# A change to a kernel

A Trainium2 kernel in raw Bass. Each change is traced through the code before it is run; then its result is given, and at the end why.

## The inputs

The reference program's inputs, by name, type and shape:

~~~text
L0_attn_x: float32 [16, 256, 128]
L0_attn_Wq: float32 [128, 128]
L0_attn_Wk: float32 [128, 128]
L0_attn_Wv: float32 [128, 128]
L0_attn_Wo: float32 [128, 128]
L0_ffn_Wr: float32 [8, 128]
L0_ffn_A: float32 [8, 64, 128]
L0_ffn_Bw: float32 [8, 128, 64]
L1_attn_Wq: float32 [128, 128]
L1_attn_Wk: float32 [128, 128]
L1_attn_Wv: float32 [128, 256]
L1_attn_Wg: float32 [128, 256]
L1_attn_Wo: float32 [256, 128]
L1_attn_gn_weight: float32 [64]
L1_ffn_Wqkv: float32 [6, 128, 3072]
L1_ffn_q_scale: float32 [6, 64]
L1_ffn_k_scale: float32 [6, 64]
L1_ffn_Wo: float32 [6, 1024, 128]
L1_ffn_ln_g: float32 [6, 128]
L1_ffn_ln_b: float32 [6, 128]
L1_ffn_W1: float32 [6, 128, 682]
L1_ffn_b1: float32 [6, 682]
L1_ffn_W2: float32 [6, 341, 128]
L1_ffn_b2: float32 [6, 128]
~~~

## The kernel

This version passes the check below. Parts that the changes do not touch are left out, as marked.

~~~python
from contextlib import ExitStack
import numpy as np
import concourse.bass as bass
from concourse import mybir
F32 = mybir.dt.float32
BF16 = mybir.dt.bfloat16
ALU = mybir.AluOpType
ACT = mybir.ActivationFunctionType
AX = mybir.AxisListType.X
P = 128
B, T, D = 16, 256, 128
PAD = 40
TILES = T // P
NEG = -1e30
EPS = 1e-5
CH = 512
NCH = B * T // CH
BEHIND = 2
PER = CH // T
# ... lines 20 to 23 left out
RH, RK, RV = 4, 32, 64
DEPTH, WH, WD, WIN = 6, 16, 64, 32
INNER = WH * WD
HALF = 8
STEPS = TILES * (WH // HALF)
NPAIR = HALF // 2
NWIN = P // WIN
MLP = 341
MC, MG = 114, 3
# ... lines 33 to 38 left out
r_weighted r_scaled r_kmasked
r_gated r_turned r_took r_wo r_added r_ready
w_shifted0 w_shifted1 w_fused w_fused_taken0 w_fused_taken1 w_qk w_q_squared w_k_squared w_k_rotated w_q_rotated w_sums w_guarded
# ... lines 42 to 48 stand in the diff
def scoped(phase):
    def run(nc, sem, *args):
        with ExitStack() as stack:
            phase(nc, sem, lambda name, shape: stack.enter_context(nc.sbuf_tensor(name, shape, F32)), *args)
    return run
def program(nc, h, out):
    def sb(name, shape):
        return nc.alloc_sbuf_tensor(name, shape, F32)
    sems = {}
    def sem(name):
        if name not in sems:
            sems[name] = nc.alloc_semaphore(name)
        return sems[name]
# ... lines 62 to 68 stand in the diff
    banks = nc.alloc_psum_tensor("banks", [P, 8, 512], F32)
    a_w = sb("a_w", [P, 4, P])
    a_hm = sb("a_hm", [P, 4])
# ... lines 72 to 85 left out
    w_qk = sb("w_qk", [P, 2 * INNER])
    w_v = sb("w_v", [P, WH // 2, P])
    w_o = sb("w_o", [P, WH // 2, P])
    w_base = sb("w_base", [P, 2 * TILES, 2 * WD])
    w_scl = sb("w_scl", [P, 2 * WD])
    w_tab = sb("w_tab", [P, 2 * TILES, 2 * WD])
    w_mask = sb("w_mask", [P, TILES, 2, P])
    m_w1 = sb("m_w1", [P, 2 * MG, MC])
    m_w2 = sb("m_w2", [MC, MG, P])
    m_col = sb("m_col", [P, 3 + 2 * MG])
    loaded = sem("loaded")
    n_loads = [0]
    with nc.Block() as block:
        @block.sync
        def _(sp):
            def load(dst, src):
# ... lines 102 to 116 left out
            sp.sem_inc(sem("m_residual"), NCH)
            sp.wait_ge(loaded, 16 * n_loads[0])
        @block.vector
        def _(dve):
# ... lines 121 to 123 left out
            nc.vector.memset(eps_col[:], EPS)
    layer_norm(nc, sem, 0, xT, norm, logv, mean_w, eps_col, banks)
    head_attention(nc, sem, xT, norm, banks, ident, a_w, a_hm, a_mask)
    layer_norm(nc, sem, 1, xT, norm, logv, mean_w, eps_col, banks)
    experts(nc, sem, xT, norm, banks, ident, e_wr, e_a, e_b, e_spread, e_before)
    layer_norm(nc, sem, 2, xT, norm, logv, mean_w, eps_col, banks)
    retention(nc, sem, xT, norm, logv, banks, ident, eps_col, r_w, r_wv, r_wg, r_wo, r_gn, r_tab, r_decay, r_hm)
    layer_norm(nc, sem, 3, xT, norm, logv, mean_w, eps_col, banks)
    kept = sb("kept", [P, B, T])
    moved = sem("moved")
# ... lines 134 to 140 stand in the diff
        def _(act):
            for b in range(0, B, PER):
# ... lines 143 to 150 stand in the diff
        def _(dve):
            for b in range(0, B, PER):
                nc.vector.tensor_tensor(kept[:, b:b + PER, :], kept[:, b:b + PER, :], xT[:, b:b + PER, PAD:PAD + T],
                                        ALU.add).then_inc(summed, 1)
        @block.sync
        def _(sp):
            for b in range(0, B, PER):
                sp.wait_ge(summed, b // PER + 1)
                sp.dma_start(out[:, b:b + PER, :], kept[:, b:b + PER, :]).then_inc(stored, 16)
            sp.wait_ge(stored, 16 * (B // PER))
def layer_norm(nc, sem, turn, xT, norm, logv, mean_w, eps_col, banks):
    mean_in, centred = sem("ln_mean"), sem("ln_centred")
    squared, var_in, logged = sem("ln_squared"), sem("ln_var"), sem("ln_logged")
    inverse, scaled = sem("ln_inverse"), sem("ln_scaled")
    done = NCH * turn
# ... lines 166 to 171 left out
    with nc.Block() as block:
        @block.tensor
        def _(pe):
            def variance(c):
                pe.wait_ge(squared, passed(done + c + 1))
                nc.tensor.matmul(banks[:, c, :], mean_w[:], chunk(logv, c), start=True, stop=True).then_inc(var_in, 1)
# ... lines 178 to 207 left out
def head_attention(nc, sem, sb, xT, norm, banks, ident, w, head_mask, mask):
# ... lines 209 to 222 left out
    S = {n: sem("a_" + n) for n in (
        "cleared xcopy proj qmasked vproj vtaken scored masked copied maxed centred0 centred1 exped turned "
        "taken valued logged inverse odone wo_done added").split()}
# ... lines 226 to 242 left out
    with nc.Block() as block:
# ... lines 244 to 249 left out
                pool.sem_inc(sem("gate"), 1)
# ... lines 251 to 268 left out
        def _(pe):
# ... lines 270 to 277 left out
                pe.sem_inc(sem("gate"), 1)
# ... lines 279 to 282 left out
            def iteration(j, k, b, n, live, more):
# ... lines 284 to 295 left out
                if live(0):
# ... lines 297 to 300 left out
                    pe.sem_inc(sem("gate"), 1)
                    for t in range(TILES):
                        for s in range(4):
                            rows = slice(32 * s, 32 * s + 32)
# ... lines 305 to 310 left out
                    pe.sem_inc(sem("gate"), 1)
                    if live(3):
                        pe.wait_ge(S["taken"], passed(n(3) * 3))
                        pe.sem_inc(sem("gate"), 1)
                    turn(0)
                    turn(1)
                if live(3):
# ... lines 318 to 322 left out
                        pe.sem_inc(sem("gate"), 1)
                        nc.tensor.matmul(banks[:, 6 + k3, :], zeros[:, 0:64].bitcast(BF16), zeros[:].bitcast(BF16),
                                         start=True, stop=False)
                    pe.sem_inc(sem("gate"), 1)
                    for t in range(TILES):
                        for add_up in range(2):
                            for s in range(4):
                                cols = slice(32 * j3, 32 * j3 + 32)
                                stationary = ones[:, cols] if add_up else v[k3][:, t, s, cols]
                                lo = T * add_up + P * t
# ... lines 333 to 339 left out
                    pe.sem_inc(sem("gate"), 1)
# ... lines 341 to 345 left out
                    pe.sem_inc(sem("gate"), 1)
# ... lines 347 to 353 left out
        def _(dve):
# ... lines 355 to 358 left out
            def add(b, k):
                dve.wait_ge(S["wo_done"], passed(b + 1))
                rows = xT[:, bass.ds(b, 1), PAD:PAD + T].rearrange("p b t -> p (b t)")
# ... lines 362 to 395 left out
        def _(act):
            nc.scalar.preload_act_table_set("natural_log_exp_and_others")
            def take_queries_keys(b, k):
                act.wait_ge(S["proj"], passed(b + 1))
                nc.scalar.activation(kT[k][:], banks[:, 7 - k, T:2 * T], ACT.Copy)
                for r in range(ROUNDS):
                    last = nc.scalar.activation(qm[k][:, r, :], banks[:, 7 - k, 0:T], ACT.Copy,
                                                scale=head_mask[:, r:r + 1])
# ... lines 404 to 410 left out
            def invert(b, k):
                act.wait_ge(S["valued"], passed(b * ROUNDS))
                nc.scalar.activation(rtotal[:], banks[:, 6 + k, T:2 * T], ACT.Ln).then_inc(S["logged"], 1)
                act.wait_ge(S["logged"], passed(b))
                nc.scalar.activation(rtotal[:], rtotal[:], ACT.Exp, scale=-1.0).then_inc(S["inverse"], 1)
# ... lines 416 to 450 left out
def experts(nc, sem, sb, xT, norm, banks, ident, wr, ea, eb, spread, before):
# ... lines 452 to 464 left out
    gated, mixed, made, applied, added = (sem("e_gated"), sem("e_mixed"), sem("e_made"), sem("e_applied"),
                                          sem("e_added"))
    steps = [0]
    with nc.Block() as block:
# ... lines 469 to 495 left out
        def _(dve):
# ... lines 497 to 520 left out
            with dve.Fori(0, B // 2) as i:
# ... lines 522 to 531 left out
                for k in range(2):
                    b = i * 2 + k
                    dve.wait_ge(applied, passed(b + 1))
                    rows = xT[:, bass.ds(b, 1), PAD:PAD + T].rearrange("p b t -> p (b t)")
# ... lines 536 to 541 left out
def retention(nc, sem, sb, xT, norm, spare, banks, ident, eps_col, w, wv, wg, wo, gn, tab, decay, head_mask):
# ... lines 543 to 553 left out
    power = sb("r_power", [P, TILES * RH])
# ... lines 555 to 557 left out
    squared, sums, ssum, inv = sem("r_squared"), sem("r_sums"), sem("r_ssum"), sem("r_inv")
    weighted, scaled = sem("r_weighted"), sem("r_scaled")
    gated, turned, took, wo_done, added = sem("r_gated"), sem("r_turned"), sem("r_took"), sem("r_wo"), sem("r_added")
    ready, kmasked = sem("r_ready"), sem("r_kmasked")
# ... lines 562 to 569 left out
    with nc.Block() as block:
# ... lines 571 to 577 left out
                    pool.sem_inc(sem("gate"), 1)
# ... lines 579 to 656 left out
        def _(dve):
            def iteration(i, k, live):
# ... lines 659 to 695 left out
                if live(2):
                    dve.wait_ge(wo_done, passed(i - 1))
                    rows = xT[:, bass.ds(i - 2, 1), PAD:PAD + T].rearrange("p b t -> p (b t)")
# ... lines 699 to 701 left out
        def _(act):
            def iteration(i, k, live):
                if live(0):
# ... lines 705 to 709 left out
                    nc.scalar.activation(v[k][:].rearrange("p t n -> p (t n)"), banks[:, 2, :], ACT.Copy)\
                        .then_inc(vgtaken, 1)
                if live(1):
                    act.wait_ge(summed, passed(i))
                    act.wait_ge(ssum, passed(i - 1))
                    nc.scalar.activation(osq[:].rearrange("p h d -> p (h d)"), banks[:, 7, :], ACT.Square)\
                        .then_inc(squared, 1)
                if live(2):
                    act.wait_ge(turned, passed(i - 1))
# ... lines 719 to 726 stand in the diff
    wvo = sb("w_vo", [P, WH, P])
    sq = sb("w_sq", [P, 2, HALF, WD])
    t1 = [sb(f"w_t1{i}", [P, 2 * HALF * WD]) for i in range(2)]
# ... lines 730 to 735 left out
    us = [sb(f"w_us{j}", [P, NWIN, 2, P]) for j in range(STEPS)]
# ... lines 737 to 744 left out
    def slot(buf, i, rows=P):
        return buf[0:rows, i * CH:(i + 1) * CH]
# ... lines 747 to 763 stand in the diff
        def one(j, seq, live, last=False):
            iteration(j, seq, lambda lag: layer * N + seq * STEPS + (j - lag + 1), live, last)
        for j in range(STEPS):
            one(j, 0, lambda lag: lag <= j)
        with eng.Fori(1, B - 1) as seq:
            for j in range(STEPS):
                one(j, seq, lambda lag: True)
        for j in range(STEPS):
# ... lines 772 to 788 left out
    with nc.Block() as block:
        @block.sync
        def _(sp):
            with sp.Fori(0, DEPTH) as layer:
                sp.wait_ge(M["residual"], finished(layer, 0))
                sp.sem_inc(sem("gate"), 1)
                sp.wait_ge(S["u_made"], passed(layer * N * 2 + N))
                sp.sem_inc(sem("gate"), 1)
                for dst, name in ((w1, "m_w1"), (w2, "m_w2"), (col, "m_col")):
                    sp.dma_start(dst[:], h[name][bass.ds(layer, 1)].squeeze(0)).then_inc(S["mlp_weights"], 16)
                sp.wait_ge(S["u_made"], passed((layer + 1) * N * 2))
                sp.sem_inc(sem("gate"), 1)
                sp.wait_ge(S["tabled"], passed(layer + 1))
                sp.sem_inc(sem("gate"), 1)
                sp.wait_ge(M["residual"], finished(layer, 2))
                sp.sem_inc(sem("gate"), 1)
                load_window_weights(sp, S["weights"], h, (layer + 1) % DEPTH, wqk, wv, wo, scl)
        @block.gpsimd
        def _(pool):
# ... lines 808 to 819 stand in the diff
                        nc.gpsimd.tensor_copy(xm[k][rows, :].rearrange("p (b t) -> p b t", b=PER),
                                              xT[rows, bass.ds(c * PER, PER), PAD - back:PAD - back + T])\
# ... lines 822 to 827 stand in the diff
                        pool.wait_ge(S[name], passed(n(0) * 2))
                        v1 = t1[j % 2][:, i * C:(i + 1) * C].rearrange("p (h s d) -> p h s d", s=2, d=WD // 2)
                        v2 = t2[j % 2][:, i * C:(i + 1) * C].rearrange("p (h s d) -> p h s d", s=2, d=WD // 2)
                        nc.gpsimd.tensor_tensor(v1, v1, v2[:, :, ::-1, :], ALU.add).then_inc(S["added"], 1)
                    if live(0):
                        add(1, "k_rotated")
                    if live(2) and j2 < 2:
# ... lines 835 to 837 left out
                        pool.sem_inc(sem("gate"), 1)
                        nc.gpsimd.tensor_copy(edge[j2][:], us[j2][:, NWIN - 1]).then_inc(S["edged"], 1)
                    if live(0):
                        add(0, "q_rotated")
                        pool.wait_ge(S["rnorm"], passed(n(0)))
                        pool.wait_ge(S["added"], passed(n(0) * 2))
                        for i in range(2):
                            v1 = t1[j % 2][:, i * C:(i + 1) * C].rearrange("p (h d) -> p h d", d=WD)
                            nc.gpsimd.tensor_tensor(v1, v1, rn[j % 2][:, i * HALF:(i + 1) * HALF].unsqueeze(2)
                                                    .broadcast_to([P, HALF, WD]), ALU.mult).then_inc(S["normed"], 1)
                    if live(2):
                        pool.wait_ge(S["inverse"], passed(n(2)))
# ... lines 850 to 859 stand in the diff
        def _(pe):
            def fuse(turn, part):
                for par in range(2):
                    if part == 1:
                        pe.wait_ge(S["fused_taken0"], passed(turn * 2 + par + 1))
                        pe.sem_inc(sem("gate"), 1)
                    rows = slice(64 * par, 64 * par + 64)
                    for g in range(NPAIR):
                        last = nc.tensor.matmul(fused_bank(par)[:, g], wv[rows, part * NPAIR + g, :],
                                                wo[rows, part * NPAIR + g, :], start=True, stop=True)
# ... lines 870 to 891 stand in the diff
                        pe.wait_ge(M["normed"], passed(done + c + 1))
                    if not early:
                        pe.wait_ge(M["made"], passed((done + c) * MG + m - 1))
                    pe.sem_inc(sem("gate"), 1)
                    for vg in range(2):
                        last = nc.tensor.matmul(banks[0:MC, pair[vg], :], w1[:, 2 * m + vg, :], nm[k],
                                                start=True, stop=True)
# ... lines 899 to 906 stand in the diff
                        last = nc.tensor.matmul(banks[:, DOWN[k], :], w2[:, m, :], hid[k][m],
                                                start=(m == 0), stop=(m == MG - 1))
                    last.then_inc(M["down"], 1)
                def iteration(j, seq, n, live, final):
                    t, hh = j // 2, j % 2
                    j1, j3 = (j - 1) % STEPS, (j - 3) % STEPS
                    x = xs[t]
                    tail = not live(0)
                    def project(i):
                        nc.tensor.matmul(banks[:, i, :], x[:], wqk[:, i * INNER + hh * C:i * INNER + (hh + 1) * C],
                                         start=True, stop=True).then_inc(S["qk"], 1)
                    def turn(i):
                        pe.wait_ge(S["normed"], passed((n(1) - 1) * 2 + i + 1))
                        pe.sem_inc(sem("gate"), 1)
                        for g in range(NPAIR):
                            lo = i * C + g * P
# ... lines 923 to 925 left out
                    def values(a):
                        if live(1) or a:
                            pe.wait_ge(S["u_taken"], passed((n(0) - 1) * 2 + a))
                        pe.sem_inc(sem("gate"), 1)
                        for w in (2 * a, 2 * a + 1):
                            lo = (w - 2 * a) * 2 * P
# ... lines 932 to 942 left out
                        pe.sem_inc(sem("gate"), 1)
# ... lines 944 to 954 left out
                            pe.wait_ge(S["residual"], passed(tiles(layer, j, seq, 4)))
                        elif hv == 0:
                            pe.wait_ge(M["residual"], finished(layer, 0))
                        pe.sem_inc(sem("gate"), 1)
# ... lines 959 to 975 left out
                    def scores():
# ... lines 977 to 980 left out
                        pe.sem_inc(sem("gate"), 1)
                        tk, hk = j1 // 2, j1 % 2
                        for par in range(2):
                            rows = slice(64 * par, 64 * par + 64)
                            bank = banks[:, 5 + par, 0:2 * P].rearrange("p (a g r) -> p g a r", a=2, r=WIN)
                            for g in range(NPAIR):
                                for w in range(NWIN):
                                    lo = tk * P + WIN * w
# ... lines 989 to 994 left out
                    if live(0):
# ... lines 996 to 1000 left out
                        if hh == 0:
                            pe.wait_ge(S[f"shifted{t}"], passed((layer * (B + 1 - t) + seq) * 2 + 2))
                        pe.sem_inc(sem("gate"), 1)
                        project(1)
                    if tail and j == 1:
                        pe.wait_ge(S["mlp_weights"], layer * 48 + 48)
                        pe.wait_ge(S["u_taken"], passed((layer + 1) * N * 2))
                        up(0, 0, 0, True)
                    if live(1):
                        if live(4):
                            pe.wait_ge(S["p_taken"], passed(n(4)))
                        elif not live(2):
                            pe.wait_ge(M["residual"], finished(layer, 0))
                        turn(0)
                    if live(0):
                        if live(1):
# ... lines 1017 to 1024 stand in the diff
                        pe.wait_ge(S["y_taken"], passed(tiles(layer, j, seq, 4)))
                        pe.sem_inc(sem("gate"), 1)
                        nc.tensor.transpose(banks[:, 7, P:2 * P], ysb[:], ident[:]).then_inc(S["y_turned"], 1)
# ... lines 1028 to 1043 stand in the diff
                        apply_probabilities()
                    if tail and j == 1:
                        pe.wait_ge(S["centred"], passed((layer + 1) * N * 2))
# ... lines 1047 to 1057 stand in the diff
                up(NCH - 1, 1, 1)
                pe.wait_ge(S["weights"], layer * 64 + 128)
                pe.sem_inc(sem("gate"), 1)
                fuse(layer + 1, 0)
                up(NCH - 1, 1, 2)
                down(NCH - 2, 0)
                fuse(layer + 1, 1)
                down(NCH - 1, 1)
# ... lines 1066 to 1071 left out
        def _(dve):
            def tables():
                nc.vector.tensor_tensor(tab[:], base[:], scl[:].unsqueeze(1).broadcast_to([P, 2 * TILES, 2 * WD]),
                                        ALU.mult).then_inc(S["tabled"], 1)
            def take_fused(turn):
                for par in range(2):
                    dve.wait_ge(S["fused"], passed(turn * 4 + 2 + par + 1))
# ... lines 1079 to 1090 stand in the diff
                                                   scalar=b1(m, 0), in1=gel[m], op0=ALU.add, op1=ALU.mult)\
                        .then_inc(M["made"], 1)
                def add_chunk(c, k):
                    dve.wait_ge(M["down"], passed(done + c + 1))
                    rows = xT[:, bass.ds(c * PER, PER), PAD:PAD + T]
                    nc.vector.scalar_tensor_tensor(
                        out=rows, in0=banks[:, DOWN[k], :].rearrange("p (b t) -> p b t", b=PER),
                        scalar=col[:, 2:3], in1=rows, op0=ALU.add, op1=ALU.add).then_inc(M["residual"], 1)
                def iteration(j, seq, n, live, final):
                    t, j2 = j // 2, (j - 2) % STEPS
                    tail = not live(0)
# ... lines 1102 to 1108 left out
                    if live(2):
                        dve.wait_ge(S["scored"], passed(n(2)))
                        score = banks[:, 5:7, 0:2 * P].rearrange("p b (a n) -> p b a n", a=2)
                        nc.vector.tensor_tensor(score, score, mask[:, j2 // 2].unsqueeze(1).broadcast_to([P, 2, 2, P]),
                                                ALU.add).then_inc(S["masked"], 1)
# ... lines 1114 to 1120 left out
                        for par in range(2):
                            nc.vector.tensor_tensor(
                                pr[j2 % 2][:, :, par * NPAIR:(par + 1) * NPAIR].rearrange("p a g r -> p g a r"),
                                heads[:, par], mx[j2 % 2][:, par * NPAIR:(par + 1) * NPAIR].unsqueeze(2).unsqueeze(3)
                                .broadcast_to([P, NPAIR, 2, WIN]), ALU.subtract).then_inc(S["centred"], 1)
                    if live(0):
                        dve.wait_ge(S["k_squared"], passed(n(0)))
                        if live(2):
                            dve.wait_ge(S["turned"], passed(n(2) * 2))
# ... lines 1130 to 1137 stand in the diff
                        rows = xT[:, bass.ds(seq - 1, 1), lo:lo + P].rearrange("p b t -> p (b t)")
                        nc.vector.tensor_tensor(rows, rows, banks[:, 7, P:2 * P], ALU.add).then_inc(S["residual"], 1)
                    if live(0):
                        nc.vector.tensor_reduce(ss[j % 2][:], sq[:].rearrange("p a h d -> p (a h) d"), AX, ALU.add)\
                            .then_inc(S["sums"], 1)
                    if live(2):
# ... lines 1144 to 1153 stand in the diff
                        hidden(0, 0, 2)
# ... lines 1155 to 1162 stand in the diff
                pairs(dve, chunk)
                hidden(NCH - 1, 1, 0)
                hidden(NCH - 1, 1, 1)
                hidden(NCH - 1, 1, 2)
                add_chunk(NCH - 2, 0)
# ... lines 1168 to 1170 left out
                add_chunk(NCH - 1, 1)
# ... lines 1172 to 1177 left out
        def _(act):
            def take_fused(turn):
                for par in range(2):
                    act.wait_ge(S["fused"], passed(turn * 4 + par + 1))
                    nc.scalar.activation(fused_weights(par, 0), fused_bank(par), ACT.Copy).then_inc(S["fused_taken0"], 1)
# ... lines 1183 to 1198 stand in the diff
                        act.wait_ge(M["made"], passed((done + c - 1) * MG + m + 1))
                    nc.scalar.activation(gel[m], banks[0:MC, UP[(k + m) % 2][1], :], ACT.Gelu, bias=b1(m, 1))\
                        .then_inc(M["gelued"], 1)
                def shift(t, seq):
                    src = xT[:, bass.ds(seq, 1), :].rearrange("p b t -> p (b t)")
                    lo = PAD + t * P
# ... lines 1205 to 1216 stand in the diff
                    def values(a):
                        act.wait_ge(S["u_made"], passed((n(0) - 1) * 2 + a + 1))
                        if a == 1 and j < 2 and live(4):
                            act.wait_ge(S["edged"], passed(layer * 2 * B + seq * 2 + j - 1))
                        nc.scalar.activation(us[j][:, 2 * a:2 * a + 2].rearrange("p w a n -> p (w a n)"),
                                             banks[:, 2, :], ACT.Copy).then_inc(S["u_taken"], 1)
# ... lines 1223 to 1236 left out
                    def take_keys():
                        hk, lo = j1 % 2, WIN + (j1 // 2) * P
                        act.wait_ge(S["turned"], passed(n(1) * 2))
                        nc.scalar.activation(kT[:, hk * NPAIR:(hk + 1) * NPAIR, lo:lo + P],
                                             banks[:, 4, :].rearrange("p (g k) -> p g k", k=P), ACT.Copy)\
                            .then_inc(S["k_turned"], 1)
                    def take_probabilities():
                        act.wait_ge(S["p_turned"], passed(n(3)))
                        nc.scalar.activation(prT[:].rearrange("p g q -> p (g q)"), banks[:, 3, :], ACT.Copy)\
                            .then_inc(S["p_taken"], 1)
                    def exponential():
# ... lines 1248 to 1270 stand in the diff
                        act.wait_ge(S["guarded"], passed(n(0)))
                        nc.scalar.activation(lg[:], lg[:], ACT.Ln, scale=65536.0, bias=floor[:, 1:2])\
                            .then_inc(S["logged"], 1)
                        act.wait_ge(S["logged"], passed(n(0)))
                        nc.scalar.activation(rn[j % 2][:], lg[:], ACT.Exp, scale=-0.5).then_inc(S["rnorm"], 1)
                    if live(2):
                        act.wait_ge(S["totalled"], passed(n(2)))
                        nc.scalar.activation(tot[j2 % 2][:], tot[j2 % 2][:], ACT.Ln).then_inc(S["total_logged"], 1)
                        act.wait_ge(S["total_logged"], passed(n(2)))
                        nc.scalar.activation(rl[j2 % 2][:], tot[j2 % 2][:], ACT.Exp, scale=-1.0).then_inc(S["inverse"], 1)
                    if live(0) and j % 2 == 0:
                        if live(1):
                            act.wait_ge(S["u_made"], passed(n(1) * 2))
                        if live(STEPS):
                            act.wait_ge(M["residual"], finished(layer, 0))
                        if j == 0:
# ... lines 1287 to 1306 stand in the diff
                        gelu(0, 0, 2, True)
                act.wait_ge(S["ready"], passed(3))
                act.wait_ge(M["residual"], passed(layer * NCH + 1))
# ... lines 1310 to 1320 stand in the diff
                take_fused(layer + 1)
                gelu(NCH - 1, 1, 2)
# ... lines 1323 to 1325 left out
def load_window_weights(sp, weights, h, layer, wqk, wv, wo, scl):
    def of(name):
        return h[name][bass.ds(layer, 1)] if not isinstance(layer, int) else h[name][layer:layer + 1]
    sp.dma_start(wqk[:], of("w_qk").squeeze(0)).then_inc(weights, 16)
    sp.dma_start(wv[:], of("w_v").squeeze(0)).then_inc(weights, 16)
    sp.dma_start(wo[:], of("w_o").squeeze(0)).then_inc(weights, 16)
    sp.dma_start(scl[:], of("w_scl").broadcast_to([P, 2 * WD])).then_inc(weights, 16)
def arranged(x, **w):
# ... lines 1334 to 1356 left out
    both = np.stack([cos, sin], 1)
# ... lines 1358 to 1366 left out
    power = ((pos - T // 2) / f(WIN // 2)).astype(f)
    scale = ((half + f(0.4 * WD)) / f(1.4 * WD)).astype(f)[None] ** power[:, None]
    cos, sin = np.cos(ang), np.sin(ang)
    tab = np.stack([np.stack([np.concatenate([cos * m, cos * m], 1) for m in (scale * f(8 * 256), 256 / scale)], 1),
# ... lines 1371 to 1386 left out
    t["m_w1"] = groups(h["L1_ffn_W1"])
    w2 = h["L1_ffn_W2"]
    w2 = np.concatenate([w2, np.zeros((DEPTH, MG * MC - MLP, D), w2.dtype)], 1)
# ... lines 1390 to 1405 left out
~~~

## The check

Each version is built for the chip and then run in the instruction-level simulator with its race detector on. The run must end, and the outputs must be finite and agree with the reference within bounds. A version can fail by a data race, a semaphore race, a deadlock, NaN or inf, wrong values, a read of memory that it has not written, or a refusal by the build. The simulator fills memory that was never written with NaN and refuses most reads of bytes that still belong to an earlier tile. The race detector takes semaphore waits and drains, with what follows from them, as order. Queue order serves between TensorE's matmuls and transposes, except in the row-tile case below; on another engine it does not order a compute instruction's write after an earlier compute instruction's read, whatever the distance. It also counts as data races, when nothing orders them, two engines on one PSUM bank and 32-partition quadrant, reads included; two matmuls from different row tiles of one tiling mode into one bank and quadrant; and two Pool instructions in which different Q7 cores both read or both write the same 16 partitions, the cores being counted from each operand's start partition. A wait on an engine's compute instruction covers its earlier compute instructions. Most reads of SBUF or PSUM bytes last written under another tensor's name are refused, padding included.

## Change 1, to the kernel above

~~~diff
--- before.py
+++ after.py
@@ -42,7 +42,7 @@
 w_logged w_rnorm w_added w_normed w_turned w_q_turned w_k_turned w_u_made w_u_taken w_edged w_scored w_masked w_maxed
 w_centred w_exped w_totalled w_total_logged w_inverse w_weighted w_p_turned w_p_taken w_valued w_y_taken w_y_turned w_residual
 w_ready w_tabled
-m_early m_shifted m_centred m_squared m_var m_logged m_inverse m_scaled m_normed m_up m_gelued m_made m_down m_residual
+m_shifted m_xturned m_binned m_merged m_varied m_inverse m_applied m_nturned m_normed m_up m_gelued m_made m_down m_residual
 """.split()
 def passed(count):
     return count + 1
@@ -62,7 +62,6 @@
     xT = sb("xT", [P, B + 1, PAD + T])
     ident = sb("ident", [P, P])
     mean_w = sb("mean_w", [P, P])
-    centre_w = sb("centre_w", [P, P])
     norm = sb("norm", [P, B * T])
     logv = sb("logv", [P, B * T])
     eps_col = sb("eps_col", [P, 1])
@@ -134,7 +133,6 @@
     with nc.Block() as block:
         @block.vector
         def _(dve):
-            nc.vector.tensor_tensor(centre_w[:], ident[:], mean_w[:], ALU.subtract)
             for b in range(0, B, PER):
                 nc.vector.tensor_copy(kept[:, b:b + PER, :], xT[:, b:b + PER, PAD:PAD + T]).then_inc(moved, 1)
         @block.scalar
@@ -143,8 +141,7 @@
                 act.wait_ge(moved, b // PER + 1)
                 nc.scalar.activation(xT[:, b:b + PER, PAD:PAD + T],
                                      norm[:, b * T:(b + PER) * T].rearrange("p (b t) -> p b t", b=PER), ACT.Copy)
-    layers(nc, sem, h, xT, norm, logv, banks, ident, mean_w, centre_w, eps_col, w_qk, w_v, w_o, w_base, w_scl, w_tab,
-           w_mask, m_w1, m_w2, m_col)
+    layers(nc, sem, h, xT, norm, logv, banks, ident, w_qk, w_v, w_o, w_base, w_scl, w_tab, w_mask, m_w1, m_w2, m_col)
     stored, summed = sem("stored"), sem("summed")
     with nc.Block() as block:
         @block.vector
@@ -719,8 +716,7 @@
                     nc.scalar.activation(oT[:].rearrange("p c t -> p (c t)"), banks[:, 0, :], ACT.Copy).then_inc(took, 1)
             pipeline(act, iteration)
 @scoped
-def layers(nc, sem, sb, h, xT, spare0, spare1, banks, ident, mean_w, centre_w, eps_col, wqk, wv, wo, base, scl, tab,
-           mask, w1, w2, col):
+def layers(nc, sem, sb, h, xT, spare0, spare1, banks, ident, wqk, wv, wo, base, scl, tab, mask, w1, w2, col):
     N = B * STEPS
     LAG = 4
     xs = [sb(f"w_xs{t}", [P, P]) for t in range(TILES)]
@@ -747,17 +743,23 @@
     xm = [slot(spare0, k) for k in range(2)]
     hid = [[slot(spare0, 2 + k * MG + m, MC) for m in range(MG)] for k in range(2)]
     gel = [slot(spare1, m, MC) for m in range(MG)]
-    squares, logs, scales = (slot(spare1, MG + i) for i in range(3))
+    turned_back = slot(spare1, MG)
+    bins = sb("m_bins", [P, PER * TILES, 6])
+    moments = sb("m_moments", [P, PER * TILES, 2])
+    spread = sb("m_spread", [P, PER * TILES])
+    inverse = sb("m_inverse_std", [P, PER * TILES])
+    power = sb("m_power", [P, PER * TILES])
     nm = [slot(spare1, MG + 3 + k) for k in range(2)]
     S = {n: sem("w_" + n) for n in (
         "weights mlp_weights shifted0 shifted1 fused fused_taken0 fused_taken1 qk q_squared k_squared k_rotated q_rotated sums "
         "guarded logged rnorm added normed turned q_turned k_turned u_made u_taken edged scored masked maxed centred "
         "exped totalled total_logged inverse weighted p_turned p_taken valued y_taken y_turned residual ready tabled").split()}
     M = {n: sem("m_" + n) for n in (
-        "early shifted centred squared var logged inverse scaled normed up gelued made down residual").split()}
+        "shifted xturned binned merged varied inverse applied nturned normed up gelued made down residual").split()}
     C = HALF * WD
     UP = ((2, 4), (5, 6))
-    XC, VAR, DOWN = 0, 1, (3, 7)
+    TM, FM, DOWN = 0, 1, (3, 7)
+    TOKENS = PER * TILES
     def tiles(layer, j, seq, lag):
         return layer * TILES * B + seq * TILES + (j - lag + 1) // 2
     def pipeline(eng, layer, iteration):
@@ -808,12 +810,13 @@
             nc.gpsimd.memset(kT[:, :, 0:WIN], 0.0).then_inc(S["ready"], 1)
             nc.gpsimd.memset(floor[:, 0:1], -1e-24).then_inc(S["ready"], 1)
             nc.gpsimd.memset(floor[:, 1:2], 65536.0 * 1e-24).then_inc(S["ready"], 1)
-            pool.wait_ge(S["ready"], passed(3))
+            nc.gpsimd.memset(power[:], -0.5).then_inc(S["ready"], 1)
+            pool.wait_ge(S["ready"], passed(4))
             pool.sem_inc(sem("gate"), 1)
             def one_layer(layer):
                 def shift_chunk(c, k):
                     pool.wait_ge(S["residual"], passed(layer * B * TILES + 2 * TILES * (c + 1)))
-                    pool.wait_ge(M["centred"], passed(layer * NCH + c - 1))
+                    pool.wait_ge(M["xturned"], passed(layer * NCH + c - 1))
                     pool.sem_inc(sem("gate"), 1)
                     made = (layer * (NCH - 2) + c - 2) * 2
                     for rows, back in ((slice(0, 64), 0), (slice(64, P), 1)):
@@ -822,6 +825,10 @@
                             .then_inc(M["shifted"], 1)
                         pool.wait_ge(M["shifted"], passed(made + 1 + back))
                         pool.sem_inc(sem("gate"), 1)
+                def invert(c):
+                    pool.wait_ge(M["varied"], passed(layer * NCH + c + 1))
+                    pool.sem_inc(sem("gate"), 1)
+                    nc.gpsimd.tensor_tensor(inverse[:], spread[:], power[:], ALU.pow).then_inc(M["inverse"], 1)
                 def iteration(j, seq, n, live, final):
                     j2 = (j - 2) % STEPS
                     def add(i, name):
@@ -850,10 +857,13 @@
                         p = pr[j % 2]
                         nc.gpsimd.tensor_tensor(p[:], p[:], rl[j % 2][:].unsqueeze(1).unsqueeze(3)
                                                 .broadcast_to([P, 2, HALF, WIN]), ALU.mult).then_inc(S["weighted"], 1)
+                    if not live(0) and j < 2:
+                        invert(j)
                 pipeline(pool, layer, iteration)
                 with pool.Fori(1, NCH // 2) as i:
                     for k in range(2):
                         shift_chunk(i * 2 + k, k)
+                        invert(i * 2 + k)
             with pool.Fori(0, DEPTH) as layer:
                 one_layer(layer)
         @block.tensor
@@ -870,22 +880,36 @@
                     last.then_inc(S["fused"], 1)
             def one_layer(layer):
                 done = layer * NCH
-                def centre(c, k, early=False):
-                    if early:
-                        pe.wait_ge(M["early"], passed((layer * 2 + c) * 2 + 2))
-                    else:
-                        pe.wait_ge(M["shifted"], passed((layer * (NCH - 2) + c - 2) * 2 + 2))
-                    if early and c == 0:
+                def turn_early(c):
+                    pe.wait_ge(S["residual"], passed(layer * B * TILES + PER * TILES * (c + 1)))
+                    if c == 0:
                         pe.wait_ge(S["k_rotated"], passed((layer + 1) * N * 2))
                         pe.wait_ge(S["q_rotated"], passed((layer + 1) * N * 2))
                     else:
-                        pe.wait_ge(M["scaled"], passed(done + c))
+                        pe.wait_ge(M["applied"], passed(done + c))
                     pe.sem_inc(sem("gate"), 1)
-                    nc.tensor.matmul(banks[:, XC, :], centre_w[:], xm[k], start=True, stop=True).then_inc(M["centred"], 1)
-                def variance(c):
-                    pe.wait_ge(M["squared"], passed(done + c + 1))
+                    for i in range(TOKENS):
+                        lo = PAD + i % TILES * P
+                        for rows, back in ((slice(0, 64), 0), (slice(64, P), 1)):
+                            last = nc.tensor.transpose(banks[:, TM, i * P + back * 64:i * P + back * 64 + 64],
+                                                       xT[rows, c * PER + i // TILES, lo - back:lo - back + P],
+                                                       ident[rows, rows])
+                    last.then_inc(M["xturned"], 1)
+                def turn_stream(c, k):
+                    pe.wait_ge(M["shifted"], passed((layer * (NCH - 2) + c - 2) * 2 + 2))
+                    pe.wait_ge(M["applied"], passed(done + c))
                     pe.sem_inc(sem("gate"), 1)
-                    nc.tensor.matmul(banks[:, VAR, :], mean_w[:], squares, start=True, stop=True).then_inc(M["var"], 1)
+                    for i in range(TOKENS):
+                        last = nc.tensor.transpose(banks[:, TM, i * P:(i + 1) * P], xm[k][:, i * P:(i + 1) * P], ident[:])
+                    last.then_inc(M["xturned"], 1)
+                def turn_back(c):
+                    pe.wait_ge(M["normed"], passed(done + c))
+                    pe.wait_ge(M["applied"], passed(done + c + 1))
+                    pe.sem_inc(sem("gate"), 1)
+                    for i in range(TOKENS):
+                        last = nc.tensor.transpose(banks[:, FM, i * P:(i + 1) * P], turned_back[:, i * P:(i + 1) * P],
+                                                   ident[:])
+                    last.then_inc(M["nturned"], 1)
                 def up(c, k, m, early=False):
                     pair = UP[(k + m) % 2]
                     if m == 0:
@@ -899,8 +923,6 @@
                     last.then_inc(M["up"], 1)
                 def down(c, k):
                     pe.wait_ge(M["residual"], finished(layer, c - 1))
-                    if k == 1:
-                        pe.wait_ge(S["residual"], passed((layer + 1) * B * TILES))
                     for m in range(MG):
                         pe.wait_ge(M["made"], passed((done + c) * MG + m + 1))
                         pe.sem_inc(sem("gate"), 1)
@@ -1017,8 +1039,6 @@
                             pe.wait_ge(S["q_rotated"], passed((n(0) - 1) * 2))
                         pe.sem_inc(sem("gate"), 1)
                         project(0)
-                    if tail and j == 0:
-                        variance(0)
                     if live(1):
                         turn(1)
                     if live(4) and j % 2 == 1:
@@ -1028,16 +1048,18 @@
                     if live(3):
                         turn_probabilities()
                     if tail and j == 1:
-                        centre(1, 1, True)
+                        turn_early(1)
                     if tail and j == 2:
-                        variance(1)
+                        turn_back(1)
                         up(0, 0, 2)
                     if live(0):
                         values(0)
                     if live(1):
                         scores()
                     if final and j == STEPS - 1:
-                        centre(0, 0, True)
+                        turn_early(0)
+                    if tail and j == 0:
+                        turn_back(0)
                     if live(0):
                         values(1)
                     if live(3):
@@ -1047,11 +1069,11 @@
                         up(0, 0, 1, True)
                 pipeline(pe, layer, iteration)
                 def chunk(c, k):
-                    centre(c + 1, 1 - k)
+                    turn_stream(c + 1, 1 - k)
                     up(c, k, 0)
-                    variance(c + 1)
                     up(c, k, 1)
                     up(c, k, 2)
+                    turn_back(c + 1)
                     down(c - 1, 1 - k)
                 pairs(pe, chunk)
                 up(NCH - 1, 1, 0)
@@ -1079,12 +1101,23 @@
                     nc.vector.tensor_copy(fused_weights(par, 1), fused_bank(par)).then_inc(S["fused_taken1"], 1)
             def one_layer(layer):
                 done = layer * NCH
-                def normalise(c, k):
+                def measure(c):
+                    dve.wait_ge(M["xturned"], passed(done + c + 1))
+                    for i in range(TOKENS):
+                        nc.vector.bn_stats(bins[:, i, :], banks[:, TM, i * P:(i + 1) * P]).then_inc(M["binned"], 1)
+                    dve.wait_ge(M["binned"], passed((done + c + 1) * TOKENS))
+                    dve.sem_inc(sem("gate"), 1)
+                    for i in range(TOKENS):
+                        nc.vector.bn_aggr(moments[:, i, :], bins[:, i, :]).then_inc(M["merged"], 1)
+                    dve.wait_ge(M["merged"], passed((done + c + 1) * TOKENS))
+                    nc.vector.tensor_scalar(spread[:], moments[:, :, 1], EPS, None, ALU.add).then_inc(M["varied"], 1)
+                def apply(c):
                     dve.wait_ge(M["inverse"], passed(done + c + 1))
-                    nc.vector.tensor_tensor(nm[k], banks[:, XC, :], scales, ALU.mult).then_inc(M["scaled"], 1)
-                    dve.wait_ge(M["scaled"], passed(done + c + 1))
-                    nc.vector.tensor_scalar(nm[k], nm[k], col[:, 0:1], col[:, 1:2], ALU.mult, ALU.add)\
-                        .then_inc(M["normed"], 1)
+                    dve.wait_ge(M["nturned"], passed(done + c))
+                    for i in range(TOKENS):
+                        last = nc.vector.tensor_scalar(turned_back[:, i * P:(i + 1) * P], banks[:, TM, i * P:(i + 1) * P],
+                                                       moments[:, i, 0:1], inverse[:, i:i + 1], ALU.subtract, ALU.mult)
+                    last.then_inc(M["applied"], 1)
                 def hidden(c, k, m):
                     dve.wait_ge(M["gelued"], passed((done + c) * MG + m + 1))
                     nc.vector.scalar_tensor_tensor(out=hid[k][m], in0=banks[0:MC, UP[(k + m) % 2][0], :],
@@ -1130,8 +1163,10 @@
                         rotate(1, "k_rotated")
                         dve.wait_ge(S["q_squared"], passed(n(0)))
                         rotate(0, "q_rotated")
+                    if tail and j == 0:
+                        apply(0)
                     if tail and j == 2:
-                        normalise(1, 1)
+                        apply(1)
                     if live(4) and j % 2 == 1:
                         dve.wait_ge(S["y_turned"], passed(tiles(layer, j, seq, 4)))
                         lo = PAD + (j // 2) * P
@@ -1144,10 +1179,10 @@
                         dve.wait_ge(S["exped"], passed(n(2)))
                         nc.vector.tensor_reduce(tot[j2 % 2][:], pr[j2 % 2][:].rearrange("p a h r -> p h a r"),
                                                 mybir.AxisListType.XY, ALU.add).then_inc(S["totalled"], 1)
-                    if tail and j == 0:
-                        dve.wait_ge(S["mlp_weights"], layer * 48 + 48)
-                        normalise(0, 0)
+                    if final and j == STEPS - 1:
+                        measure(0)
                     if tail and j == 1:
+                        measure(1)
                         hidden(0, 0, 0)
                         hidden(0, 0, 1)
                     if tail and j == 3:
@@ -1155,8 +1190,9 @@
                 dve.wait_ge(S["tabled"], passed(layer + 1))
                 pipeline(dve, layer, iteration)
                 def chunk(c, k):
+                    measure(c + 1)
                     hidden(c, k, 0)
-                    normalise(c + 1, 1 - k)
+                    apply(c + 1)
                     hidden(c, k, 1)
                     hidden(c, k, 2)
                     add_chunk(c - 1, 1 - k)
@@ -1183,16 +1219,10 @@
             def one_layer(layer):
                 done = layer * NCH
                 nc.scalar.preload_act_table_set("natural_log_exp_and_others")
-                def square(c):
-                    act.wait_ge(M["centred"], passed(done + c + 1))
-                    nc.scalar.activation(squares, banks[:, XC, :], ACT.Square).then_inc(M["squared"], 1)
-                def invert(c, load=True):
-                    if load:
-                        nc.scalar.preload_act_table_set("natural_log_exp_and_others")
-                    act.wait_ge(M["var"], passed(done + c + 1))
-                    nc.scalar.activation(logs, banks[:, VAR, :], ACT.Ln, bias=eps_col[:]).then_inc(M["logged"], 1)
-                    act.wait_ge(M["logged"], passed(done + c + 1))
-                    nc.scalar.activation(scales, logs, ACT.Exp, scale=-0.5).then_inc(M["inverse"], 1)
+                def finish(c, k):
+                    act.wait_ge(M["nturned"], passed(done + c + 1))
+                    nc.scalar.activation(nm[k], banks[:, FM, :], ACT.Identity, scale=col[:, 0:1], bias=col[:, 1:2])\
+                        .then_inc(M["normed"], 1)
                 def gelu(c, k, m, early=False):
                     act.wait_ge(M["up"], passed((done + c) * MG + m + 1))
                     if not early:
@@ -1205,12 +1235,6 @@
                     for rows, back in ((slice(0, 64), 0), (slice(64, P), 1)):
                         nc.scalar.activation(xs[t][rows, :], src[rows, lo - back:lo - back + P], ACT.Copy)\
                             .then_inc(S[f"shifted{t}"], 1)
-                def shift_chunk(c):
-                    act.wait_ge(S["residual"], passed(layer * B * TILES + 2 * TILES * (c + 1)))
-                    for rows, back in ((slice(0, 64), 0), (slice(64, P), 1)):
-                        nc.scalar.activation(xm[c][rows, :].rearrange("p (b t) -> p b t", b=PER),
-                                             xT[rows, c * PER:(c + 1) * PER, PAD - back:PAD - back + T], ACT.Copy)\
-                            .then_inc(M["early"], 1)
                 def iteration(j, seq, n, live, final):
                     j1, j2 = (j - 1) % STEPS, (j - 2) % STEPS
                     tail = not live(0)
@@ -1248,23 +1272,14 @@
                         act.wait_ge(S["centred"], passed(n(2) * 2))
                         p = pr[j2 % 2][:].rearrange("p a h r -> p (a h r)")
                         nc.scalar.activation(p, p, ACT.Exp).then_inc(S["exped"], 1)
-                    if tail:
-                        if live(2):
-                            exponential()
-                        if j == 0:
-                            invert(0, False)
-                        if live(1):
-                            take_keys()
-                        if live(3):
-                            take_probabilities()
-                    else:
-                        if live(1):
-                            take_keys()
-                        if live(3):
-                            take_probabilities()
+                    if live(1):
+                        take_keys()
+                    if live(3):
+                        take_probabilities()
+                    if live(0):
                         values(0)
-                        if live(2):
-                            exponential()
+                    if live(2):
+                        exponential()
                     if live(0):
                         act.wait_ge(S["sums"], passed(n(0)))
                         nc.scalar.activation(lg[:], ss[j % 2][:], ACT.Relu, bias=floor[:, 0:1]).then_inc(S["guarded"], 1)
@@ -1287,20 +1302,17 @@
                             shift(1, seq)
                         else:
                             shift(0, seq + 1)
-                    if final and j in (1, 2):
-                        shift_chunk(j - 1)
-                    if final and j == STEPS - 1:
-                        square(0)
                     if live(0):
                         values(1)
+                    if tail and j == 0:
+                        act.wait_ge(S["mlp_weights"], layer * 48 + 48)
+                        finish(0, 0)
                     if tail and j == 2:
-                        invert(1)
+                        finish(1, 1)
                     if live(3) and j % 2 == 0:
                         act.wait_ge(S["valued"], passed(n(3)))
                         nc.scalar.activation(ysb[:], banks[:, 7, 0:P], ACT.Copy).then_inc(S["y_taken"], 1)
                     if tail and j == 1:
-                        square(1)
-                        act.wait_ge(S["mlp_weights"], layer * 48 + 48)
                         gelu(0, 0, 0, True)
                         gelu(0, 0, 1, True)
                     if tail and j == 3:
@@ -1310,11 +1322,10 @@
                 shift(0, 0)
                 pipeline(act, layer, iteration)
                 def chunk(c, k):
-                    square(c + 1)
                     gelu(c, k, 0)
-                    invert(c + 1)
                     gelu(c, k, 1)
                     gelu(c, k, 2)
+                    finish(c + 1, 1 - k)
                 pairs(act, chunk)
                 gelu(NCH - 1, 1, 0)
                 gelu(NCH - 1, 1, 1)
~~~

### Trace

1. Hunks in order.
- Semaphore list: `m_early`, `m_centred`, `m_squared` and others go; `m_xturned`, `m_binned`, `m_merged`, `m_varied`, `m_applied`, `m_nturned` come.
- `centre_w` goes, with its one write and its argument.
- `layers` loses `mean_w`, `centre_w`, `eps_col`.
- Buffers: `turned_back` (slot 3 of `spare1`), `bins`, `moments`, `spread`, `inverse`, `power`. Banks `TM, FM = 0, 1`, `TOKENS = 4`.
- Pool: memset of `power`, ready count 4, `shift_chunk` waits `xturned`, new `invert(c)` at tail j = 0, 1 and in the stream loop.
- PE: `turn_early`, `turn_stream`, `turn_back` replace `centre` and `variance`; `down` loses a wait.
- DVE: `measure` and `apply` replace `normalise`, at other places.
- ACT: `finish` replaces `square` and `invert`; `shift_chunk` goes; the tail order changes.

2. Names and sizes. `PER = 512 // 256 = 2` and `TILES = 2`, so four 128-token blocks fill one 512-column fp32 bank. The new tiles are at most 24 floats per partition, while `centre_w` frees 128. `power` is written by the memset, and `pool.wait_ge(S["ready"], passed(4))` precedes its read. `spread` is written by `tensor_scalar`, then `varied` is awaited by `invert`. No unwritten read appears here.

3. Operands. `bn_stats` and `apply` take one PSUM tensor each and write SBUF. `invert` on Pool reads and writes SBUF only, and the Trainium skill bars Pool only from PSUM. `finish` reads PSUM with `[P,1]` scale and bias from `col`, and waits for `mlp_weights` at tail j = 0. The Trainium skill does not say whether Pool accepts `ALU.pow` or which forms `bn_stats` takes, so nothing is concluded from that.

4. `turn_early(0)` runs at the final sequence, j = 7. For i = 0:
- back = 0: `xT[0:64, 0, 40:168]` against `ident[0:64, 0:64]` into `banks[:, 0, 0:64]`.
- back = 1: `xT[64:128, 0, 39:167]` against `ident[64:128, 64:128]` into `banks[:, 0, 64:128]`.

Each contracts over 64 partitions and yields 128 output partitions. The eight transposes alternate between start partitions 0 and 64, up to columns 448:512.

5. Is queue order enough between those eight? By the Trainium skill's tensor engine page a transpose is a MATMUL with transpose mode on, and its row tile comes from where the operands start in SBUF. Rows 0 and 64 are therefore two row tiles of a 64-row mode. All outputs are in bank 0 on all four quadrants. The PSUM page says different row tiles may not access one bank at the same time, and measured two such writes colliding. Disjoint columns do not help. The loop contains no wait: `pe.sem_inc(sem("gate"), 1)` stands before it and `last.then_inc(M["xturned"], 1)` only after its last transpose. The untouched code gives each half its own bank: `fused_bank(par)` in `fuse`, `banks[:, 5 + par, ...]` in `scores`. Under the check this pair is a data race, and it follows from program text on every schedule. `turn_early(1)` repeats it.

6. Does PE reach `turn_early(0)`? Its waits are `residual` at layer 0 `passed(4)`, long met, and `k_rotated`, `q_rotated` at `passed(N*2)`. The rotations of final j = 7 are on DVE before its `measure(0)`, which ends that iteration, so they arrive. The transposes execute in layer 0.

7. `turn_stream`: `xm[k][:, ...]` with full `ident` uses 128 rows, a single row tile, so queue order holds between its transposes. It waits for `applied` at `done + c`, so DVE has finished with bank 0. `turn_back` is also 128-row, into bank 1, after `normed` at `done + c`. These are ordered.

8. DVE reuse of the small tiles. `measure(c)` writes `bins` after `xturned` at `done+c+1`. `binned` is awaited before `bn_aggr`, and `merged` before `spread`, which also covers the reads of `bins`. The next `xturned` needs `applied` at `done+c`, and `apply` needs `inverse`, so Pool's read of `spread` and the `moments` reads precede the rewrite. `turned_back` is rewritten after `nturned` at `done + c`. Closed.

9. Tail j = 0 in layer 0, assuming the left-out tail call uses seq = B, as the counts require. `n(2) = N - 1` there. DVE order: mask and `centred`, then `apply(0)`, then the `live(2)` block that waits `exped` and increments `totalled`. `apply(0)` waits for `M["inverse"]` at `passed(1)`. That increment comes from Pool's `invert(0)`, placed after `pool.wait_ge(S["inverse"], passed(n(2)))`.

10. Who raises `S["inverse"]` to that count? ACT, after `act.wait_ge(S["totalled"], passed(n(2)))`. The count N - 1 of `totalled` is this very step's `tensor_reduce`, which stands behind `apply(0)` on DVE. The loop is DVE `apply(0)` → Pool `invert(0)` → ACT `S["inverse"]` → DVE `totalled` → behind `apply(0)`. The removed code called `normalise(0, 0)` after `totalled`, and its `inverse` came from ACT ahead of that wait. This is a hang of its own, not schedule dependent.

11. Which is met first? The transposes of step 4 are issued at final j = 7, one iteration before the tail. PE passes them without needing `apply(0)`, and `xturned` from them is even what lets `measure(0)` proceed to the point of the hang. The semaphore loop shows when engines stop in the run.

12. Remaining places. `down` for k = 1 drops `S["residual"]`. Bank 7 is first used by `down(1, 1)`; its `made` wait covers earlier DVE work, including the last y additions, which DVE issues in the pipeline before. ACT's `finish` writes `nm[1 - k]` after `gelu(c, k, 2)`. At c = 2 the old reader `up(1, ...)` was already awaited through `up` counts. Both close.

13. Weighing. Two faults stand: the row-tile conflict in bank 0 during `turn_early(0)`, and the hang at tail j = 0. Both are certain, and the conflict executes earlier, so a data race is the forecast; a hang is the alternative if the detector reports only at the end of a run.

Verdict before the run: it fails with a data race (chance of passing: 3 in 100).

### Result

The version failed with a data race.

~~~text
PsumBankConflict: PSUM bank conflict (core 0): PE WRITE(banks) and the earlier PE WRITE(banks) both use PSUM bank 0, partitions 0-31, and nothing orders them: the earlier instruction is PE instruction #7949 and engine PE is only synchronized with PE instructions through #7903. PSUM collision: two Tensor Engine matmuls from different row tiles (stationary operands at SBUF partitions 0 and 64, tiling mode 64x128) write the same PSUM bank quadrant (partitions 0-127 and 0-127) without ordering. The PE array runs different row tiles of one tiling mode concurrently; on trn2 this is NRT error 1004 (PSUM_COLLISION) at 4 or more fp32 columns per matmul and silently wrong sums at 1-2 columns.
Prior Instruction I-5558 :  PE Matmult out=[dt.float32@banks_set:[[4096, 128], [1, 64]]] in=[dt.float32@ident_set:[[128, 64], [1, 64]], dt.float32@xT_set+40:[[5032, 64], [1, 128]]] start_tensor_calc=True stop_tensor_calc=True is_transpose=True tile_size=(64, 128) tile_position=(0, 0) 
Current Instruction I-5559 :  PE Matmult out=[dt.float32@banks_set+64:[[4096, 128], [1, 64]]] in=[dt.float32@ident_set+8256:[[128, 64], [1, 64]], dt.float32@xT_set+322087:[[5032, 64], [1, 128]]] start_tensor_calc=True stop_tensor_calc=True is_transpose=True tile_size=(64, 128) tile_position=(64, 0) 
~~~

## Trying a fix

Step 5 found it: I-5558 and I-5559 are the two halves in `turn_early`, stationary partitions 0 and 64, mode 64x128, bank 0, PE synchronized only through #7903. A wait between halves is needed. Step 10's hang needs `apply(0)` behind `totalled`.

~~~diff
--- before.py
+++ after.py
@@ -43,5 +43,5 @@
 w_centred w_exped w_totalled w_total_logged w_inverse w_weighted w_p_turned w_p_taken w_valued w_y_taken w_y_turned w_residual
 w_ready w_tabled
-m_shifted m_xturned m_binned m_merged m_varied m_inverse m_applied m_nturned m_normed m_up m_gelued m_made m_down m_residual
+m_shifted m_halved m_xturned m_binned m_merged m_varied m_inverse m_applied m_nturned m_normed m_up m_gelued m_made m_down m_residual
 """.split()
 def passed(count):
@@ -756,5 +756,5 @@
         "exped totalled total_logged inverse weighted p_turned p_taken valued y_taken y_turned residual ready tabled").split()}
     M = {n: sem("m_" + n) for n in (
-        "shifted xturned binned merged varied inverse applied nturned normed up gelued made down residual").split()}
+        "shifted halved xturned binned merged varied inverse applied nturned normed up gelued made down residual").split()}
     C = HALF * WD
     UP = ((2, 4), (5, 6))
@@ -889,11 +889,14 @@
                         pe.wait_ge(M["applied"], passed(done + c))
                     pe.sem_inc(sem("gate"), 1)
-                    for i in range(TOKENS):
-                        lo = PAD + i % TILES * P
-                        for rows, back in ((slice(0, 64), 0), (slice(64, P), 1)):
+                    for rows, back in ((slice(0, 64), 0), (slice(64, P), 1)):
+                        if back:
+                            pe.wait_ge(M["halved"], passed(layer * 2 + c + 1))
+                            pe.sem_inc(sem("gate"), 1)
+                        for i in range(TOKENS):
+                            lo = PAD + i % TILES * P
                             last = nc.tensor.transpose(banks[:, TM, i * P + back * 64:i * P + back * 64 + 64],
                                                        xT[rows, c * PER + i // TILES, lo - back:lo - back + P],
                                                        ident[rows, rows])
-                    last.then_inc(M["xturned"], 1)
+                        last.then_inc(M["xturned" if back else "halved"], 1)
                 def turn_stream(c, k):
                     pe.wait_ge(M["shifted"], passed((layer * (NCH - 2) + c - 2) * 2 + 2))
@@ -1164,6 +1167,4 @@
                         dve.wait_ge(S["q_squared"], passed(n(0)))
                         rotate(0, "q_rotated")
-                    if tail and j == 0:
-                        apply(0)
                     if tail and j == 2:
                         apply(1)
@@ -1182,4 +1183,6 @@
                     if final and j == STEPS - 1:
                         measure(0)
+                    if tail and j == 0:
+                        apply(0)
                     if tail and j == 1:
                         measure(1)
~~~

The four transposes from partition 0 finish before those from partition 64 start, so no two row tiles meet in bank 0. With `apply(0)` after `totalled`, ACT raises `S["inverse"]`, Pool reaches `invert(0)`, and the tail goes on. The new risk is the `halved` count: it is likely that the left-out code raises every listed name by one, as `passed` requires. Faults in the stream, never run so far, could still show. Chance of passing: 77 in 100.

The patched version passed the check.

The pass confirms that ordering the halves cures the row-tile conflict; the patched version was not run on a chip. It gives up the overlap of the two row tiles inside `turn_early`. The try calls a wait needed, but it is not the only cure: a PSUM bank for each half would also keep the row tiles apart. The count of `halved` rested on left-out lines, as the forecast says, and the pass bears it out. No run showed the hang or tested moving `apply(0)` alone, so that hunk's need is argued from code.

## Why change 1 failed

The deciding rule is in the Trainium skill's PSUM page and in the message: different row tiles of one mode may not write one bank and quadrant unordered. Before the change ACT's `shift_chunk` copied both halves into `xm`, and one 128-row matmul read them, so no second row tile existed there. A chip would be harmed: that page measured error 1004 at 4 or more fp32 columns, and each write here has 64.

The trace in hindsight. Steps 4, 6 and 11 misnumber the final step: `STEPS = TILES * (WH // HALF)` is 2 * (16 // 8) = 4, so `j == STEPS - 1` is j = 3, not j = 7. The order of events that they argue from is unchanged. Step 8's `applied` at `done+c` holds only with c as the next turn's own number, and `turn_early(0)` waits for `k_rotated` and `q_rotated` instead; the step's conclusion stands. Step 5 decided it, after step 4 laid out the operands. Step 5's comparison with `fused_bank(par)` rests on a definition left out; `banks[:, 5 + par, ...]` in `scores` is printed.

The hang of steps 9 and 10 was not run and rests on the left-out tail call, as step 9 says, so step 13's "certain" is too strong for it. It is likely real: Pool's `invert(0)` stood behind the `S["inverse"]` wait, and `apply(0)` stood ahead of `totalled`. The patched version breaks that loop, since `apply(0)` now follows `totalled`. The first result settles which fault the check meets first, as step 11 ordered them.

To carry over. When matmuls or transposes of one tiling mode read operands from different row tiles, such as those that start at partitions 0 and 64, check that they write no PSUM bank and 32-partition quadrant in common or that a wait or an explicit drain orders them; disjoint columns and queue order do not protect two row tiles.
